# A change to a kernel

A Trainium2 kernel in raw Bass. Each change is traced through the code before it is run; then its result is given, and at the end why.

## The kernel

This version passes the check below.

~~~python
import concourse.bass as bass
from concourse import mybir
from contextlib import ExitStack
import numpy as np
P = 128
FEATURES = 27
DIM = 128
DENSE = 16
MACRO = 2 * P
N_ONE_HOT = 11
GATHER_ALL = (1, 3, 5, 7)
GROUP = 4
PIECE = 32
def feature_order(table_rows):
    one_hot = sorted(range(len(table_rows)), key=lambda f: (table_rows[f], f))[:N_ONE_HOT]
    return [f for f in range(len(table_rows)) if f not in one_hot], one_hot
def row_groups(t):
    ng = FEATURES - N_ONE_HOT
    return [(f, GROUP) for f in range(0, ng, GROUP)] + [(FEATURES - 1, 1)] * (t // 2 in GATHER_ALL)
def pair_blocks():
    return [(1, 0, 8, 0, 8, 8), (1, 0, 16, 0, 8, 16), (1, 0, 24, 0, 2, 24), (3, 8, 4, 0, 4, 4), (6, 4, 2, 0, 2, 2),
            (13, 2, 1, 0, 1, 1), (26, 1, 0, 0, 1, 1)]
def pair_rows(order):
    rows = []
    for count, step, r0, c0, height, width in pair_blocks():
        for b in range(count):
            for r in range(height):
                for c in range(width):
                    j, i = order[b * step + r0 + r + 1], order[b * step + c0 + c]
                    rows.append(max(i, j) * (max(i, j) - 1) // 2 + min(i, j))
    assert sorted(rows) == list(range(FEATURES * (FEATURES - 1) // 2))
    return rows
def build(nc, dense_t, index_t, ids_t, tables, w1, b1, w2, b2, w3, out):
    f32, f32r, i32 = mybir.dt.float32, mybir.dt.float32r, mybir.dt.int32
    ALU, ACT = mybir.AluOpType, mybir.ActivationFunctionType
    gathered, one_hot = feature_order([t.shape[0] for t in tables])
    NG, NO = len(gathered), len(one_hot)
    order = gathered + one_hot
    MACROS = ids_t.shape[0]
    LAST = MACROS - 1
    TILES = 2 * MACROS
    ROWS_P = 125
    CHUNKS = [tables[f].shape[0] // ROWS_P for f in one_hot]
    WIDTHS = sorted(set(CHUNKS))
    HID1, HID2 = w2.shape
    NJ = FEATURES - 1
    BLOCK = 32
    QUADS = P // 4
    BANK = 512
    QB = QUADS // 2
    PAIRS = FEATURES * NJ // 2
    KC = 3
    K_PAIRS = PAIRS - 2 * P
    K_LAST = K_PAIRS + DENSE + 1
    N1, N2 = HID1 // P, HID2 // P
    TG = NG // GROUP
    RING = 7
    SLOTS = 3
    HOTS = 4
    BANKS = 4
    GROUPS = [(k, 2) for k in range(0, NO - 1, 2)] + [(NO - 1, 1)]
    NGR = len(GROUPS)
    UNITS = [CHUNKS[k] // 2 for k, n in GROUPS]
    PIECES = [2 * n * MACRO // PIECE for k, n in GROUPS]
    assert NG == TG * GROUP and all(CHUNKS[k] == CHUNKS[k + n - 1] for k, n in GROUPS)
    assert all(tables[f].shape[0] == ROWS_P * c for f, c in zip(one_hot, CHUNKS)) and N2 == 2
    EARLY = NGR - 1
    looks = [(m, g) for m in range(MACROS) for g in range(NGR) if g < EARLY or m not in GATHER_ALL]
    look_no = {x: i for i, x in enumerate(looks)}
    first_unit, units = {}, 0
    for m, g in looks:
        first_unit[m, g] = units
        units += UNITS[g]
    turns = [(t, g) for t in range(TILES) for g in range(len(row_groups(t)))]
    turn_no = {x: i for i, x in enumerate(turns)}
    index_at, rows_due, columns, counts = [], [], 0, [0] * RING
    for i, (t, g) in enumerate(turns):
        index_at.append(columns)
        columns += row_groups(t)[g][1]
        counts[i % RING] += 16 * row_groups(t)[g][1]
        rows_due.append(counts[i % RING])
    bank_uses = [("look", 0, g) for g in range(EARLY)]
    for m in range(MACROS):
        for h in range(2):
            bank_uses += [("turn", 2 * m + h, g) for g in range(len(row_groups(2 * m + h)))]
            after = [(m, 4)] * (m > 0) + [(m, 5), (m + 1, 0), (m + 1, 1)] if h == 0 else [(m + 1, 2), (m + 1, 3)]
            bank_uses += [("look", *x) for x in after if x in look_no]
    use_of = {u: i for i, u in enumerate(bank_uses)}
    ctx = ExitStack()
    with ctx:
        def sb(name, shape, dt=f32):
            return ctx.enter_context(nc.sbuf_tensor(name, shape, dt))
        def sem(name):
            return ctx.enter_context(nc.semaphore(name))
        ident = sb("ident", [P, P])
        shifts = {w: sb(f"shifts{w}", [P, 2]) for w in WIDTHS}
        table_hi = [sb(f"table_hi{k}", [P, CHUNKS[k], DIM], f32r) for k in range(NO)]
        table_lo = [sb(f"table_lo{k}", [P, CHUNKS[k], DIM], f32r) for k in range(NO)]
        index = sb("index", [P, columns], i32)
        rows = [sb(f"rows{r}", [P, GROUP * DIM]) for r in range(RING)]
        id_rows = [sb(f"id_rows{s}", [P, 2 * MACRO], i32) for s in range(2)]
        shifted = [sb(f"shifted{s}", [P, max(PIECES) + 1, PIECE + 2]) for s in range(2)]
        hot = [sb(f"hot{s}", [P, (max(PIECES) + 1) * PIECE], f32r) for s in range(HOTS)]
        emb = [sb(f"emb{s}", [P, QUADS, 4, FEATURES]) for s in range(SLOTS)]
        byj = sb("byj", [P, 2, NJ, BLOCK])
        feats = sb("feats", [P, 2, PAIRS])
        feats_t = sb("feats_t", [P, KC, MACRO])
        w1_sb = sb("w1_sb", [P, KC, HID1])
        w2_sb = sb("w2_sb", [P, N1, HID2])
        b2_sb = sb("b2_sb", [P, N2])
        w3_sb = sb("w3_sb", [P, N2])
        h1 = sb("h1", [P, N1, MACRO])
        h2 = sb("h2", [P, N2, MACRO])
        ones = sb("ones", [P, 1])
        weighed_h2 = sb("weighed_h2", [P, MACRO])
        y_row = sb("y_row", [1, MACRO])
        places = [emb[2][:, :, :, :].rearrange("p q s f -> p (q s f)")[:, i * 1024:(i + 1) * 1024] for i in range(3)]
        places += [byj[:, :, :, :].rearrange("p h j i -> p (h j i)"), h1[:, :, :].rearrange("p n b -> p (n b)"),
                   w1_sb[:, :, :].rearrange("p c n -> p (c n)"), w2_sb[:, :, :].rearrange("p c n -> p (c n)")]
        PLACE = [0, 1, 2, 3, 4, 5, 6, 0, 4, 6, 5]
        coming = [places[PLACE[k]][0:ROWS_P, 0:CHUNKS[k] * DIM].rearrange("p (c d) -> p c d", c=CHUNKS[k])
                  for k in range(NO)]
        look = [ctx.enter_context(nc.psum_tensor(f"look{i}", [P, BANK], f32)) for i in range(BANKS)]
        prod = ctx.enter_context(nc.psum_tensor("prod", [P, 2, BANK], f32))
        mlp = [ctx.enter_context(nc.psum_tensor(f"mlp{i}", [P, BANK], f32)) for i in range(2)]
        tail_banks = [[mlp[1], mlp[0], mlp[0], mlp[1]], [look[0], look[1], look[2], look[3]]]
        zeroed = sem("zeroed")
        consts_made = sem("consts_made")
        pads_set = sem("pads_set")
        weights_in = sem("weights_in")
        table_in = [sem(f"table_in{k}") for k in range(NO)]
        hi_made = sem("hi_made")
        lo_made = sem("lo_made")
        index_in = sem("index_in")
        rows_in = [sem(f"rows_in{r}") for r in range(RING)]
        ids_in = [sem(f"ids_in{s}") for s in range(2)]
        ids_shifted = sem("ids_shifted")
        hot_made = sem("hot_made")
        hot_used = sem("hot_used")
        turned_rows = sem("turned_rows")
        look_read = sem("look_read")
        prod_full = sem("prod_full")
        blocks_turned = sem("blocks_turned")
        pairs_packed = sem("pairs_packed")
        dense_in = sem("dense_in")
        turned_full, turned_read = sem("turned_full"), sem("turned_read")
        l1_full, l1_read = sem("l1_full"), sem("l1_read")
        l2_full, l2_read = sem("l2_full"), sem("l2_read")
        h2_half_weighed = sem("h2_half_weighed")
        h2_weighed = sem("h2_weighed")
        l3_full, l3_read = sem("l3_full"), sem("l3_read")
        y_out = sem("y_out")
        N_WEIGHTS = KC + 4
        N_CONSTS = len(WIDTHS) + 3
        block = ctx.enter_context(nc.Block())
        @block.sync
        def _(sp):
            def load_table(k):
                if PLACE[k] in PLACE[:k]:
                    sp.wait_ge(lo_made, PLACE.index(PLACE[k]) + 1)
                rows_of = tables[one_hot[k]].rearrange("(p c) d -> p c d", c=CHUNKS[k])
                for lo, hi in ((0, 112), (112, ROWS_P)):
                    sp.dma_start(coming[k][lo:hi, :, :], rows_of[lo:hi, :, :]).then_inc(table_in[k], 16)
            def load_ids(m, g):
                if (m, g) not in look_no:
                    return
                k, n = GROUPS[g]
                use = look_no[m, g]
                if use >= 2:
                    sp.wait_ge(ids_shifted, use - 1)
                sp.dma_start(id_rows[use % 2][:, 0:n * MACRO].rearrange("p (f b) -> p f b", f=n),
                             ids_t[m:m + 1, k:k + n, :].broadcast_to([P, n, MACRO])).then_inc(ids_in[use % 2], 16)
            def load_weights():
                for c in range(KC):
                    n = P if c < KC - 1 else K_LAST - 1
                    sp.dma_start(w1_sb[0:n, c, :], w1[c * P:c * P + n, :]).then_inc(weights_in, 16)
                sp.dma_start(w1_sb[K_LAST - 1:K_LAST, KC - 1, :], b1).then_inc(weights_in, 16)
                sp.dma_start(w2_sb[:, :, :], w2.rearrange("(c p) n -> p c n", p=P)).then_inc(weights_in, 16)
                sp.dma_start(b2_sb[:, :], b2).then_inc(weights_in, 16)
                sp.dma_start(w3_sb[:, :], w3).then_inc(weights_in, 16)
            def store_y(u):
                sp.wait_ge(l3_read, u + 1)
                sp.dma_start(out[u * MACRO:(u + 1) * MACRO, :].rearrange("b o -> o b"),
                             y_row[0:1, :]).then_inc(y_out, 16)
            def store_last_y(h):
                sp.wait_ge(l3_read, LAST + h + 1)
                at = LAST * MACRO + h * P
                sp.dma_start(out[at:at + P, :].rearrange("b o -> o b"),
                             y_row[0:1, h * P:(h + 1) * P]).then_inc(y_out, 16)
            for g in range(EARLY):
                load_ids(0, g)
                load_table(2 * g)
                load_table(2 * g + 1)
            load_table(NO - 1)
            load_ids(0, EARLY)
            for g in range(NGR):
                load_ids(1, g)
            sp.wait_ge(lo_made, NO)
            load_weights()
            for m in range(2, MACROS):
                load_ids(m, 0)
                for g in range(1, NGR):
                    load_ids(m, g)
                if m >= 3:
                    store_y(m - 3)
            store_y(LAST - 2)
            store_y(LAST - 1)
            store_last_y(0)
            store_last_y(1)
            sp.wait_ge(y_out, 16 * (MACROS + 1))
        @block.gpsimd
        def _(pool):
            nc.gpsimd.memset(ident[:, :], 0.0).then_inc(zeroed, 1)
            for w in WIDTHS:
                nc.gpsimd.iota(shifts[w][:, :], pattern=[[-(w // 2), 2]], base=0, channel_multiplier=-w,
                               allow_small_or_imprecise_dtypes=True).then_inc(consts_made, 1)
            for s in range(2):
                nc.gpsimd.memset(shifted[s][:, max(PIECES), :], 0.0).then_inc(consts_made, 1)
            pool.wait_ge(zeroed, 1)
            nc.gpsimd.affine_select(out=ident[:, :], in_=ident[:, :], compare_op=ALU.not_equal, fill=1.0,
                                    base=0, pattern=[[-1, P]], channel_multiplier=1).then_inc(consts_made, 1)
            pool.wait_ge(index_in, 16)
            for use, (t, g) in enumerate(turns):
                r = use % RING
                if use >= RING:
                    pool.wait_ge(turned_rows, use - RING + 1)
                first, n = row_groups(t)[g]
                for i in range(n):
                    at = index_at[use] + i
                    nc.gpsimd.indirect_dma_start(
                        out=rows[r][:, i * DIM:(i + 1) * DIM], out_offset=None, in_=tables[order[first + i]],
                        in_offset=bass.IndirectOffsetOnAxis(ap=index[:, at:at + 1], axis=0),
                    ).then_inc(rows_in[r], 16)
        @block.tensor
        def _(pe):
            pe.wait_ge(consts_made, N_CONSTS)
            pe.wait_ge(pads_set, 3)
            def open_bank(use):
                i = use_of[use]
                if i >= BANKS:
                    pe.wait_ge(look_read, i - BANKS + 1)
                return look[i % BANKS]
            def turn_rows(t, first=0, last=None):
                for g in range(first, len(row_groups(t)) if last is None else last):
                    use = turn_no[t, g]
                    bank = open_bank(("turn", t, g))
                    pe.wait_ge(rows_in[use % RING], rows_due[use])
                    for i in range(row_groups(t)[g][1]):
                        done = nc.tensor.transpose(bank[:, i * P:(i + 1) * P], rows[use % RING][:, i * DIM:(i + 1) * DIM],
                                                   ident[:, :])
                    done.then_inc(turned_rows, 1)
            def look_up(m, g, t=None, quads=()):
                k, n = GROUPS[g]
                bank = open_bank(("look", m, g))
                if m == 0:
                    pe.wait_ge(lo_made, k + n)
                for u in range(UNITS[g]):
                    x = first_unit[m, g] + u
                    pe.wait_ge(hot_made, x + 1)
                    for part in range(2):
                        c = part * UNITS[g] + u
                        for i in range(n):
                            at = (part * n + i) * MACRO
                            seen = hot[x % HOTS][0:ROWS_P, at:at + MACRO]
                            half = bank[:, i * MACRO:(i + 1) * MACRO]
                            nc.tensor.matmul(half, table_hi[k + i][0:ROWS_P, c, :], seen,
                                             start=(c == 0 and i == 0), stop=False, skip_group_check=True)
                            last = nc.tensor.matmul(half, table_lo[k + i][0:ROWS_P, c, :], seen,
                                                    start=False, stop=(c == CHUNKS[k] - 1), skip_group_check=True)
                    last.then_inc(hot_used, 1)
                    if quads and quads[u + 1] > quads[u]:
                        products(t, quads[u], quads[u + 1])
            def products(t, lo, hi):
                if lo == 0:
                    read = use_of["turn", t, len(row_groups(t)) - 1]
                    for g in (4, 5):
                        read = max(read, use_of.get(("look", t // 2, g), 0))
                    pe.wait_ge(look_read, read + 1)
                    if t > 0:
                        pe.wait_ge(blocks_turned, t)
                e = emb[t % SLOTS]
                for q in range(lo, hi):
                    bank = prod[:, q // QB, 0:NJ * QB].rearrange("p (j q) -> p j q", q=QB)
                    for s in range(4):
                        last = nc.tensor.matmul(bank[BLOCK * s:BLOCK * s + NJ, :, q % QB],
                                                e[:, q, s, 0:NJ], e[:, q, s, 1:FEATURES],
                                                start=True, stop=True, tile_position=(0, BLOCK * s))
                if hi == QUADS:
                    last.then_inc(prod_full, 1)
            def turn_chunk(c, h, bank, at):
                n = P if c < KC - 1 else K_PAIRS
                return nc.tensor.transpose(bank[0:n, at:at + P], feats[:, h, c * P:c * P + n], ident[:, :])
            def layer1_units(bank, at, n, lo, hi):
                for c in range(KC):
                    k = P if c < KC - 1 else K_LAST
                    done = nc.tensor.matmul(bank[:, at:at + hi - lo], w1_sb[0:k, c, n * P:(n + 1) * P],
                                            feats_t[0:k, c, lo:hi], start=(c == 0), stop=(c == KC - 1))
                return done
            def layer2_units(bank, at, n, lo, hi):
                for c in range(N1):
                    done = nc.tensor.matmul(bank[:, at:at + hi - lo], w2_sb[:, c, n * P:(n + 1) * P],
                                            h1[:, c, lo:hi], start=(c == 0), stop=(c == N1 - 1))
                return done
            def turn_feats(u):
                pe.wait_ge(pairs_packed, u + 1)
                if u > 0:
                    pe.wait_ge(l2_read, u)
                for c in (0, 1):
                    for h in range(2):
                        last = turn_chunk(c, h, mlp[0], c * MACRO + h * P)
                last.then_inc(turned_full, 1)
                if u > 0:
                    pe.wait_ge(l3_read, u)
                for h in range(2):
                    last = turn_chunk(2, h, mlp[1], h * P)
                last.then_inc(turned_full, 1)
            def layer1(u, t=None):
                pe.wait_ge(turned_read, u * 2 + 2)
                pe.wait_ge(dense_in, u * 16 + 16)
                if u == 0:
                    pe.wait_ge(weights_in, 16 * N_WEIGHTS)
                for n in range(N1):
                    last = layer1_units(mlp[n // 2], (n % 2) * MACRO, n, 0, MACRO)
                    if n % 2 == 1:
                        last.then_inc(l1_full, 1)
                    if t is not None:
                        products(t, n * QUADS // N1, (n + 1) * QUADS // N1)
            def layer2(u):
                pe.wait_ge(l1_read, u * 2 + 2)
                for n in range(N2):
                    last = layer2_units(mlp[0], n * MACRO, n, 0, MACRO)
                last.then_inc(l2_full, 1)
            def layer3(u):
                pe.wait_ge(h2_weighed, u + 1)
                nc.tensor.matmul(mlp[1][0:1, 0:MACRO], ones[:, :], weighed_h2[:, :],
                                 start=True, stop=True).then_inc(l3_full, 1)
            def turn_tail(h):
                pe.wait_ge(pairs_packed, LAST + h + 1)
                for c in range(KC):
                    last = turn_chunk(c, h, tail_banks[h][0], c * P)
                last.then_inc(turned_full, 1)
            def layer1_tail(h, t=None):
                pe.wait_ge(turned_read, LAST * 2 + h + 1)
                if h == 0:
                    pe.wait_ge(dense_in, LAST * 16 + 16)
                    pe.wait_ge(l2_read, LAST)
                for n in range(N1):
                    last = layer1_units(tail_banks[h][1], n * P, n, h * P, (h + 1) * P)
                    if n == N1 - 1:
                        last.then_inc(l1_full, 1)
                    if t is not None:
                        products(t, n * QUADS // N1, (n + 1) * QUADS // N1)
            def layer2_tail(h):
                pe.wait_ge(l1_read, LAST * 2 + h + 1)
                for n in range(N2):
                    last = layer2_units(tail_banks[h][2], n * P, n, h * P, (h + 1) * P)
                last.then_inc(l2_full, 1)
            def layer3_tail(h):
                pe.wait_ge(l2_read, LAST + h + 1)
                if h == 0:
                    pe.wait_ge(l3_read, LAST)
                for c in range(N2):
                    last = nc.tensor.matmul(tail_banks[h][3][0:1, 0:P], w3_sb[:, c:c + 1], h2[:, c, h * P:(h + 1) * P],
                                            start=(c == 0), stop=(c == N2 - 1))
                last.then_inc(l3_full, 1)
            FIRST_QUADS = (0, 0, 8, 8, 16)
            THEN_QUADS = (16, 16, 24, 24, 32)
            def macro(m):
                turn_rows(2 * m)
                if m > 0:
                    look_up(m, 4)
                if (m, 5) in look_no:
                    look_up(m, 5)
                if m > 1:
                    layer3(m - 2)
                if m < LAST:
                    look_up(m + 1, 0, 2 * m, FIRST_QUADS)
                if m > 0:
                    turn_feats(m - 1)
                if m < LAST:
                    look_up(m + 1, 1, 2 * m, THEN_QUADS)
                if m > 0:
                    layer1(m - 1, 2 * m if m == LAST else None)
                turn_rows(2 * m + 1, 0, None if m < LAST else TG - 1)
                if m > 0:
                    layer2(m - 1)
                if m < LAST:
                    look_up(m + 1, 2, 2 * m + 1, FIRST_QUADS)
                    look_up(m + 1, 3, 2 * m + 1, THEN_QUADS)
            for g in range(EARLY):
                look_up(0, g)
            for m in range(MACROS):
                macro(m)
            turn_rows(TILES - 1, TG - 1)
            turn_tail(0)
            layer1_tail(0, TILES - 1)
            layer3(LAST - 1)
            layer2_tail(0)
            turn_tail(1)
            layer1_tail(1)
            layer3_tail(0)
            layer2_tail(1)
            layer3_tail(1)
        @block.scalar
        def _(act):
            def load_dense(u):
                if u > 0:
                    act.wait_ge(l1_full, u * 2)
                act.dma_start(feats_t[K_PAIRS:K_PAIRS + DENSE, KC - 1, :],
                              dense_t[:, u * MACRO:(u + 1) * MACRO]).then_inc(dense_in, 16)
            def round_table(k):
                act.wait_ge(table_in[k], 32)
                nc.scalar.copy(table_hi[k][0:ROWS_P, :, :], coming[k]).then_inc(hi_made, 1)
            def copy_turned(t, first=0, last=None):
                for g in range(first, len(row_groups(t)) if last is None else last):
                    f, n = row_groups(t)[g]
                    act.wait_ge(turned_rows, turn_no[t, g] + 1)
                    nc.scalar.copy(emb[t % SLOTS][:, :, :, f:f + n].rearrange("p q s f -> p s q f"),
                                   look[use_of["turn", t, g] % BANKS][:, 0:n * P].rearrange("p (f s q) -> p s q f", s=4, q=QUADS)
                                   ).then_inc(look_read, 1)
            def shift_ids(m, g):
                k, n = GROUPS[g]
                if (m, g) not in look_no:
                    return
                use = look_no[m, g]
                act.wait_ge(ids_in[use % 2], 16 * (use // 2 + 1))
                if use >= 2:
                    before = looks[use - 2]
                    act.wait_ge(hot_made, first_unit[before] + UNITS[before[1]])
                ids = id_rows[use % 2][0:ROWS_P, 0:n * MACRO].rearrange("p (a b) -> p a b", b=PIECE)
                for part in range(2):
                    lo, hi = part * PIECES[g] // 2, (part + 1) * PIECES[g] // 2
                    done = nc.scalar.activation(shifted[use % 2][0:ROWS_P, lo:hi, 0:PIECE], ids, ACT.Identity,
                                                bias=shifts[CHUNKS[k]][0:ROWS_P, part:part + 1])
                done.then_inc(ids_shifted, 1)
            def copy_looked_up(m, g):
                k, n = GROUPS[g]
                act.wait_ge(hot_used, first_unit[m, g] + UNITS[g])
                bank = look[use_of["look", m, g] % BANKS][:, 0:n * MACRO].rearrange("p (f b) -> p f b", f=n)
                for h in range(2):
                    done = nc.scalar.copy(
                        emb[(2 * m + h) % SLOTS][:, :, :, NG + k:NG + k + n].rearrange("p q s f -> p s q f"),
                        bank[:, :, h * P:(h + 1) * P].rearrange("p f (s q) -> p s q f", s=4))
                done.then_inc(look_read, 1)
            def relu1(u):
                for i in range(2):
                    act.wait_ge(l1_full, u * 2 + i + 1)
                    nc.scalar.activation(h1[:, 2 * i:2 * i + 2, :].rearrange("p n b -> p (n b)"),
                                         mlp[i][:, :], ACT.Relu).then_inc(l1_read, 1)
            def relu2(u):
                act.wait_ge(l2_full, u + 1)
                if u > 0:
                    act.wait_ge(h2_weighed, u)
                else:
                    act.wait_ge(weights_in, 16 * N_WEIGHTS)
                for n in range(N2):
                    done = nc.scalar.activation(h2[:, n, :], mlp[0][:, n * MACRO:(n + 1) * MACRO], ACT.Relu,
                                                bias=b2_sb[:, n:n + 1])
                done.then_inc(l2_read, 1)
            def relu1_tail(h):
                act.wait_ge(l1_full, LAST * 2 + h + 1)
                nc.scalar.activation(h1[:, :, h * P:(h + 1) * P],
                                     tail_banks[h][1][:, :].rearrange("p (n b) -> p n b", n=N1),
                                     ACT.Relu).then_inc(l1_read, 1)
            def relu2_tail(h):
                act.wait_ge(h2_weighed, LAST)
                act.wait_ge(l2_full, LAST + h + 1)
                for n in range(N2):
                    done = nc.scalar.activation(h2[:, n, h * P:(h + 1) * P], tail_banks[h][2][:, n * P:(n + 1) * P],
                                                ACT.Relu, bias=b2_sb[:, n:n + 1])
                done.then_inc(l2_read, 1)
            def macro(m):
                copy_turned(2 * m, 0, 3)
                if m > 0:
                    shift_ids(m + 1, 0)
                copy_turned(2 * m, 3)
                if m == 0:
                    round_table(NO - 1)
                else:
                    copy_looked_up(m, 4)
                shift_ids(m + 1, 1)
                if (m, 5) in look_no:
                    copy_looked_up(m, 5)
                if m < LAST:
                    shift_ids(m + 1, 2)
                    shift_ids(m + 1, 3)
                    act.wait_ge(prod_full, 2 * m + 1)
                    copy_looked_up(m + 1, 0)
                    copy_looked_up(m + 1, 1)
                if m > 0:
                    relu1(m - 1)
                    load_dense(m)
                copy_turned(2 * m + 1, 0, None if m < LAST else TG - 1)
                if m > 0:
                    relu2(m - 1)
                if m < LAST:
                    shift_ids(m + 1, 4)
                    copy_looked_up(m + 1, 2)
                    shift_ids(m + 1, 5)
                    copy_looked_up(m + 1, 3)
            act.dma_start(index[:, :], index_t).then_inc(index_in, 16)
            act.wait_ge(pads_set, 3)
            act.wait_ge(consts_made, N_CONSTS)
            load_dense(0)
            shift_ids(0, 0)
            round_table(0)
            round_table(1)
            shift_ids(0, 1)
            round_table(2)
            round_table(3)
            shift_ids(0, 2)
            round_table(4)
            round_table(5)
            copy_looked_up(0, 0)
            shift_ids(0, 3)
            round_table(6)
            round_table(7)
            copy_looked_up(0, 1)
            shift_ids(0, 4)
            round_table(8)
            round_table(9)
            copy_looked_up(0, 2)
            shift_ids(0, 5)
            copy_looked_up(0, 3)
            shift_ids(1, 0)
            copy_looked_up(0, 4)
            for m in range(MACROS):
                macro(m)
            copy_turned(TILES - 1, TG - 1)
            relu1_tail(0)
            relu2_tail(0)
            relu1_tail(1)
            relu2_tail(1)
        @block.vector
        def _(dve):
            nc.vector.memset(prod[:, :, :], 0.0).then_inc(pads_set, 1)
            nc.vector.memset(feats_t[96:P, KC - 1, :], 1.0).then_inc(pads_set, 1)
            nc.vector.memset(ones[:, :], 1.0).then_inc(pads_set, 1)
            dve.wait_ge(consts_made, N_CONSTS)
            def make_rest(k):
                dve.wait_ge(hi_made, k + 1)
                nc.vector.tensor_tensor(table_lo[k][0:ROWS_P, :, :], coming[k],
                                        table_hi[k][0:ROWS_P, :, :].bitcast(f32), ALU.subtract).then_inc(lo_made, 1)
            def make_hot(m, g, first=0, last=None):
                use = look_no[m, g]
                if first == 0:
                    dve.wait_ge(ids_shifted, use + 1)
                pieces = PIECES[g] + (1 if m > 0 else 0)
                for u in range(first, UNITS[g] if last is None else last):
                    x = first_unit[m, g] + u
                    if x >= HOTS:
                        dve.wait_ge(hot_used, x - HOTS + 1)
                    nc.vector.tensor_scalar(hot[x % HOTS][0:ROWS_P, 0:pieces * PIECE].rearrange("p (a b) -> p a b", b=PIECE),
                                            shifted[use % 2][0:ROWS_P, 0:pieces, 0:PIECE],
                                            float(u), None, ALU.is_equal).then_inc(hot_made, 1)
            def copy_feats_t(u):
                dve.wait_ge(turned_full, u * 2 + 1)
                nc.vector.tensor_copy(feats_t[:, 0:2, :].rearrange("p c b -> p (c b)"), mlp[0][:, :]).then_inc(turned_read, 1)
                dve.wait_ge(turned_full, u * 2 + 2)
                nc.vector.tensor_copy(feats_t[0:K_PAIRS, 2, :], mlp[1][0:K_PAIRS, 0:MACRO]).then_inc(turned_read, 1)
            def copy_tail(h):
                dve.wait_ge(turned_full, LAST * 2 + h + 1)
                bank = tail_banks[h][0]
                nc.vector.tensor_copy(feats_t[:, 0:2, h * P:(h + 1) * P],
                                      bank[:, 0:2 * P].rearrange("p (c b) -> p c b", c=2))
                nc.vector.tensor_copy(feats_t[0:K_PAIRS, 2, h * P:(h + 1) * P],
                                      bank[0:K_PAIRS, 2 * P:3 * P]).then_inc(turned_read, 1)
            def turn_blocks(t):
                dve.wait_ge(prod_full, t + 1)
                if t >= 2:
                    dve.wait_ge(pairs_packed, t // 2)
                nc.vector.transpose(byj[:, t % 2, :, :],
                                    prod[:, :, 0:NJ * QB].rearrange("p b (j q) -> p j b q", q=QB)
                                    ).then_inc(blocks_turned, 1)
            def pack_pairs(m, lo, hi):
                dve.wait_ge(blocks_turned, 2 * m + hi)
                if m > 0:
                    dve.wait_ge(turned_full, 2 * m)
                cells = byj[:, lo:hi, :, :].rearrange("p h j i -> p h (j i)")
                to = 0
                for count, step, r0, c0, height, width in pair_blocks():
                    at, size = r0 * BLOCK + c0, count * height * width
                    if count == 1:
                        part = byj[:, lo:hi, r0:r0 + height, c0:c0 + width]
                        packed = feats[:, lo:hi, to:to + size].rearrange("p h (r c) -> p h r c", r=height)
                    elif height == 1:
                        part = cells[:, :, at:NJ * BLOCK:step * (BLOCK + 1)]
                        packed = feats[:, lo:hi, to:to + size]
                    else:
                        span = step * (BLOCK + 1)
                        part = cells[:, :, 0:count * span].rearrange("p h (b x) -> p h b x", x=span)
                        part = part[:, :, :, r0 * BLOCK:(r0 + height) * BLOCK]
                        part = part.rearrange("p h b (r i) -> p h b r i", i=BLOCK)[:, :, :, :, c0:c0 + width]
                        packed = feats[:, lo:hi, to:to + size].rearrange("p h (b r c) -> p h b r c", b=count, r=height)
                    done = nc.vector.tensor_copy(packed, part)
                    to += size
                done.then_inc(pairs_packed, 1)
            def weigh_h2(u):
                dve.wait_ge(l2_read, u + 1)
                if u > 0:
                    dve.wait_ge(l3_full, u)
                nc.vector.tensor_scalar(weighed_h2[:, :], h2[:, 0, :], w3_sb[:, 0:1], None, ALU.mult
                                        ).then_inc(h2_half_weighed, 1)
                dve.wait_ge(h2_half_weighed, u + 1)
                nc.vector.scalar_tensor_tensor(weighed_h2[:, :], h2[:, 1, :], w3_sb[:, 1:2], weighed_h2[:, :],
                                               ALU.mult, ALU.add).then_inc(h2_weighed, 1)
            def copy_y(u):
                dve.wait_ge(l3_full, u + 1)
                if u > 0:
                    dve.wait_ge(y_out, u * 16)
                nc.vector.tensor_copy(y_row[0:1, :], mlp[1][0:1, 0:MACRO]).then_inc(l3_read, 1)
            def copy_tail_y(h):
                dve.wait_ge(l3_full, LAST + h + 1)
                if h == 0:
                    dve.wait_ge(y_out, LAST * 16)
                nc.vector.tensor_copy(y_row[0:1, h * P:(h + 1) * P], tail_banks[h][3][0:1, 0:P]).then_inc(l3_read, 1)
            def macro(m):
                if m > 0:
                    make_hot(m, 4, 3)
                else:
                    make_rest(NO - 1)
                if (m, 5) in look_no:
                    make_hot(m, 5)
                if m < LAST:
                    make_hot(m + 1, 0)
                if m > 1:
                    copy_y(m - 2)
                if m > 0:
                    pack_pairs(m - 1, 0, 2)
                if m == LAST:
                    return
                make_hot(m + 1, 1)
                if m > 0:
                    copy_feats_t(m - 1)
                make_hot(m + 1, 2, 0, 3)
                turn_blocks(2 * m)
                make_hot(m + 1, 2, 3)
                make_hot(m + 1, 3, 0, 3)
                if m > 0:
                    weigh_h2(m - 1)
                make_hot(m + 1, 3, 3)
                make_hot(m + 1, 4, 0, 3)
                turn_blocks(2 * m + 1)
            for g in range(EARLY):
                make_hot(0, g, 0, 2)
                make_rest(2 * g)
                make_rest(2 * g + 1)
                make_hot(0, g, 2)
            for m in range(MACROS):
                macro(m)
            copy_feats_t(LAST - 1)
            turn_blocks(TILES - 2)
            pack_pairs(LAST, 0, 1)
            copy_tail(0)
            weigh_h2(LAST - 1)
            turn_blocks(TILES - 1)
            pack_pairs(LAST, 1, 2)
            copy_y(LAST - 1)
            copy_tail(1)
            copy_tail_y(0)
            copy_tail_y(1)
def kernel(**inputs):
    import concourse.bacc as bacc
    from concourse.bass_utils import run_bass_kernel_spmd
    nc = bacc.Bacc("TRN2", target_bir_lowering=False, num_devices=1)
    arrays = {}
    def give(name, array):
        array = np.ascontiguousarray(array)
        arrays[f"in_{name}"] = array
        return nc.dram_tensor(f"in_{name}", array.shape, mybir.dt.from_np(array.dtype), kind="ExternalInput").ap()
    tables = [np.asarray(inputs[f"tbl_{f}"]) for f in range(FEATURES)]
    gathered, one_hot = feature_order([t.shape[0] for t in tables])
    w1 = np.asarray(inputs["W_top1"])
    pairs = FEATURES * (FEATURES - 1) // 2
    rows = pair_rows(gathered + one_hot) + list(range(pairs, w1.shape[0]))
    ids = np.asarray(inputs["ids"])
    out = nc.dram_tensor("out_0", (ids.shape[0], 1), mybir.dt.float32, kind="ExternalOutput").ap()
    ids_t = ids[:, one_hot].reshape(-1, MACRO, len(one_hot)).transpose(0, 2, 1)
    order = gathered + one_hot
    index_t = np.stack([ids[t * P:(t + 1) * P, order[f + i]] for t in range(len(ids) // P)
                        for f, n in row_groups(t) for i in range(n)], axis=1)
    build(nc, give("dense_t", np.asarray(inputs["dense_ctx"]).T), give("index_t", index_t), give("ids_t", ids_t),
          [give(f"tbl_{f}", t) for f, t in enumerate(tables)],
          give("w1", w1[rows]), give("b1", np.asarray(inputs["b_top1"]).reshape(1, -1)),
          give("w2", inputs["W_top2"]), give("b2", np.asarray(inputs["b_top2"]).reshape(-1, P).T),
          give("w3", np.asarray(inputs["W_top3"]).reshape(-1, P).T), out)
    return run_bass_kernel_spmd(nc, [arrays], core_ids=[0]).results[0]["out_0"]
~~~

## The check

Each version is built for the chip and then run in the instruction-level simulator with its race detector on. The run must end, and the outputs must be finite and agree with the reference within bounds. A version can fail by a data race, a semaphore race, a deadlock, NaN or inf, wrong values, a read of memory that it has not written, or a refusal by the build. The simulator fills memory that was never written with NaN and refuses most reads of bytes that still belong to an earlier tile.

## Change 1, to the kernel above

~~~diff
--- before.py
+++ after.py
@@ -64,8 +64,8 @@
     PIECES = [2 * n * MACRO // PIECE for k, n in GROUPS]
     assert NG == TG * GROUP and all(CHUNKS[k] == CHUNKS[k + n - 1] for k, n in GROUPS)
     assert all(tables[f].shape[0] == ROWS_P * c for f, c in zip(one_hot, CHUNKS)) and N2 == 2
-    EARLY = NGR - 1
-    looks = [(m, g) for m in range(MACROS) for g in range(NGR) if g < EARLY or m not in GATHER_ALL]
+    EARLY = 4
+    looks = [(m, g) for m in range(MACROS) for g in range(NGR) if g < NGR - 1 or m not in GATHER_ALL]
     look_no = {x: i for i, x in enumerate(looks)}
     first_unit, units = {}, 0
     for m, g in looks:
@@ -83,7 +83,7 @@
     for m in range(MACROS):
         for h in range(2):
             bank_uses += [("turn", 2 * m + h, g) for g in range(len(row_groups(2 * m + h)))]
-            after = [(m, 4)] * (m > 0) + [(m, 5), (m + 1, 0), (m + 1, 1)] if h == 0 else [(m + 1, 2), (m + 1, 3)]
+            after = [(m, 4), (m, 5), (m + 1, 0), (m + 1, 1)] if h == 0 else [(m + 1, 2), (m + 1, 3)]
             bank_uses += [("look", *x) for x in after if x in look_no]
     use_of = {u: i for i, u in enumerate(bank_uses)}
     ctx = ExitStack()
@@ -114,12 +114,14 @@
         ones = sb("ones", [P, 1])
         weighed_h2 = sb("weighed_h2", [P, MACRO])
         y_row = sb("y_row", [1, MACRO])
-        places = [emb[2][:, :, :, :].rearrange("p q s f -> p (q s f)")[:, i * 1024:(i + 1) * 1024] for i in range(3)]
+        places = [emb[2][:, :, :, :].rearrange("p q s f -> p (q s f)")[:, i * 1024:] for i in range(3)]
         places += [byj[:, :, :, :].rearrange("p h j i -> p (h j i)"), h1[:, :, :].rearrange("p n b -> p (n b)"),
                    w1_sb[:, :, :].rearrange("p c n -> p (c n)"), w2_sb[:, :, :].rearrange("p c n -> p (c n)")]
-        PLACE = [0, 1, 2, 3, 4, 5, 6, 0, 4, 6, 5]
+        PLACE = [0, 1, 2, 3, 4, 5, 6, 0, 1, 3, 2]
         coming = [places[PLACE[k]][0:ROWS_P, 0:CHUNKS[k] * DIM].rearrange("p (c d) -> p c d", c=CHUNKS[k])
                   for k in range(NO)]
+        first_ids = feats_t[0:NGR, 0:2, :].bitcast(i32).rearrange("p c b -> p (c b)")
+        first_ids_f = feats[:, :, :].rearrange("p h i -> p (h i)")[0:NGR, 0:2 * MACRO]
         look = [ctx.enter_context(nc.psum_tensor(f"look{i}", [P, BANK], f32)) for i in range(BANKS)]
         prod = ctx.enter_context(nc.psum_tensor("prod", [P, 2, BANK], f32))
         mlp = [ctx.enter_context(nc.psum_tensor(f"mlp{i}", [P, BANK], f32)) for i in range(2)]
@@ -131,8 +133,12 @@
         table_in = [sem(f"table_in{k}") for k in range(NO)]
         hi_made = sem("hi_made")
         lo_made = sem("lo_made")
+        first_index_in = sem("first_index_in")
         index_in = sem("index_in")
         rows_in = [sem(f"rows_in{r}") for r in range(RING)]
+        first_ids_in = sem("first_ids_in")
+        first_ids_cast = sem("first_ids_cast")
+        ids_spread = sem("ids_spread")
         ids_in = [sem(f"ids_in{s}") for s in range(2)]
         ids_shifted = sem("ids_shifted")
         hot_made = sem("hot_made")
@@ -166,7 +172,7 @@
                     return
                 k, n = GROUPS[g]
                 use = look_no[m, g]
-                if use >= 2:
+                if use >= NGR + 2:
                     sp.wait_ge(ids_shifted, use - 1)
                 sp.dma_start(id_rows[use % 2][:, 0:n * MACRO].rearrange("p (f b) -> p f b", f=n),
                              ids_t[m:m + 1, k:k + n, :].broadcast_to([P, n, MACRO])).then_inc(ids_in[use % 2], 16)
@@ -187,12 +193,10 @@
                 at = LAST * MACRO + h * P
                 sp.dma_start(out[at:at + P, :].rearrange("b o -> o b"),
                              y_row[0:1, h * P:(h + 1) * P]).then_inc(y_out, 16)
-            for g in range(EARLY):
-                load_ids(0, g)
-                load_table(2 * g)
-                load_table(2 * g + 1)
-            load_table(NO - 1)
-            load_ids(0, EARLY)
+            sp.dma_start(first_ids, ids_t.rearrange("m f b -> (m f b)")[0:NGR * 2 * MACRO].rearrange("(g i) -> g i", g=NGR)
+                         ).then_inc(first_ids_in, 16)
+            for k in range(NO):
+                load_table(k)
             for g in range(NGR):
                 load_ids(1, g)
             sp.wait_ge(lo_made, NO)
@@ -219,9 +223,11 @@
             pool.wait_ge(zeroed, 1)
             nc.gpsimd.affine_select(out=ident[:, :], in_=ident[:, :], compare_op=ALU.not_equal, fill=1.0,
                                     base=0, pattern=[[-1, P]], channel_multiplier=1).then_inc(consts_made, 1)
-            pool.wait_ge(index_in, 16)
+            pool.wait_ge(first_index_in, 16)
             for use, (t, g) in enumerate(turns):
                 r = use % RING
+                if (t, g) == (1, 0):
+                    pool.wait_ge(index_in, 16)
                 if use >= RING:
                     pool.wait_ge(turned_rows, use - RING + 1)
                 first, n = row_groups(t)[g]
@@ -240,6 +246,11 @@
                 if i >= BANKS:
                     pe.wait_ge(look_read, i - BANKS + 1)
                 return look[i % BANKS]
+            def spread_ids(g):
+                if g >= 2:
+                    pe.wait_ge(ids_shifted, g - 1)
+                nc.tensor.matmul(prod[:, g % 2, :], ident[0:NGR, g:g + 1].broadcast_to([NGR, P]), first_ids_f,
+                                 start=True, stop=True).then_inc(ids_spread, 1)
             def turn_rows(t, first=0, last=None):
                 for g in range(first, len(row_groups(t)) if last is None else last):
                     use = turn_no[t, g]
@@ -278,6 +289,8 @@
                     pe.wait_ge(look_read, read + 1)
                     if t > 0:
                         pe.wait_ge(blocks_turned, t)
+                    else:
+                        pe.wait_ge(ids_shifted, NGR)
                 e = emb[t % SLOTS]
                 for q in range(lo, hi):
                     bank = prod[:, q // QB, 0:NJ * QB].rearrange("p (j q) -> p j q", q=QB)
@@ -367,8 +380,7 @@
             THEN_QUADS = (16, 16, 24, 24, 32)
             def macro(m):
                 turn_rows(2 * m)
-                if m > 0:
-                    look_up(m, 4)
+                look_up(m, 4)
                 if (m, 5) in look_no:
                     look_up(m, 5)
                 if m > 1:
@@ -387,8 +399,12 @@
                 if m < LAST:
                     look_up(m + 1, 2, 2 * m + 1, FIRST_QUADS)
                     look_up(m + 1, 3, 2 * m + 1, THEN_QUADS)
+            pe.wait_ge(first_ids_cast, 1)
+            spread_ids(0)
+            spread_ids(1)
             for g in range(EARLY):
                 look_up(0, g)
+                spread_ids(g + 2)
             for m in range(MACROS):
                 macro(m)
             turn_rows(TILES - 1, TG - 1)
@@ -423,11 +439,15 @@
                 if (m, g) not in look_no:
                     return
                 use = look_no[m, g]
-                act.wait_ge(ids_in[use % 2], 16 * (use // 2 + 1))
+                if m > 0:
+                    act.wait_ge(ids_in[use % 2], 16 * ((use - NGR) // 2 + 1))
+                else:
+                    act.wait_ge(ids_spread, g + 1)
                 if use >= 2:
                     before = looks[use - 2]
                     act.wait_ge(hot_made, first_unit[before] + UNITS[before[1]])
-                ids = id_rows[use % 2][0:ROWS_P, 0:n * MACRO].rearrange("p (a b) -> p a b", b=PIECE)
+                ids = id_rows[use % 2][:, :] if m > 0 else prod[:, g % 2, :]
+                ids = ids[0:ROWS_P, 0:n * MACRO].rearrange("p (a b) -> p a b", b=PIECE)
                 for part in range(2):
                     lo, hi = part * PIECES[g] // 2, (part + 1) * PIECES[g] // 2
                     done = nc.scalar.activation(shifted[use % 2][0:ROWS_P, lo:hi, 0:PIECE], ids, ACT.Identity,
@@ -471,13 +491,14 @@
                 done.then_inc(l2_read, 1)
             def macro(m):
                 copy_turned(2 * m, 0, 3)
-                if m > 0:
+                if m == 0:
+                    round_table(NO - 1)
+                else:
                     shift_ids(m + 1, 0)
                 copy_turned(2 * m, 3)
                 if m == 0:
-                    round_table(NO - 1)
-                else:
-                    copy_looked_up(m, 4)
+                    shift_ids(m + 1, 0)
+                copy_looked_up(m, 4)
                 shift_ids(m + 1, 1)
                 if (m, 5) in look_no:
                     copy_looked_up(m, 5)
@@ -498,7 +519,8 @@
                     copy_looked_up(m + 1, 2)
                     shift_ids(m + 1, 5)
                     copy_looked_up(m + 1, 3)
-            act.dma_start(index[:, :], index_t).then_inc(index_in, 16)
+            act.dma_start(index[:, 0:NG], index_t[:, 0:NG]).then_inc(first_index_in, 16)
+            act.dma_start(index[:, NG:], index_t[:, NG:]).then_inc(index_in, 16)
             act.wait_ge(pads_set, 3)
             act.wait_ge(consts_made, N_CONSTS)
             load_dense(0)
@@ -518,12 +540,10 @@
             copy_looked_up(0, 1)
             shift_ids(0, 4)
             round_table(8)
+            copy_looked_up(0, 2)
             round_table(9)
-            copy_looked_up(0, 2)
             shift_ids(0, 5)
             copy_looked_up(0, 3)
-            shift_ids(1, 0)
-            copy_looked_up(0, 4)
             for m in range(MACROS):
                 macro(m)
             copy_turned(TILES - 1, TG - 1)
@@ -536,6 +556,8 @@
             nc.vector.memset(prod[:, :, :], 0.0).then_inc(pads_set, 1)
             nc.vector.memset(feats_t[96:P, KC - 1, :], 1.0).then_inc(pads_set, 1)
             nc.vector.memset(ones[:, :], 1.0).then_inc(pads_set, 1)
+            dve.wait_ge(first_ids_in, 16)
+            nc.vector.tensor_copy(first_ids_f, first_ids).then_inc(first_ids_cast, 1)
             dve.wait_ge(consts_made, N_CONSTS)
             def make_rest(k):
                 dve.wait_ge(hi_made, k + 1)
@@ -641,7 +663,7 @@
                 make_hot(m + 1, 3, 3)
                 make_hot(m + 1, 4, 0, 3)
                 turn_blocks(2 * m + 1)
-            for g in range(EARLY):
+            for g in range(NGR - 1):
                 make_hot(0, g, 0, 2)
                 make_rest(2 * g)
                 make_rest(2 * g + 1)
~~~

### Trace

1. Hunks in order.
 - `EARLY = 4`; `looks` keeps its contents by using `NGR - 1`.
 - `bank_uses`: look (0,4) moves from before the turns of t=0 to after them.
 - `places`: the `emb[2]` slices run to the end. `PLACE` moves tables 8, 9, 10 to places 1, 3, 2.
 - New views: `first_ids` (in `feats_t`) and `first_ids_f` (in `feats`).
 - New semaphores: `first_index_in`, `first_ids_in`, `first_ids_cast`, `ids_spread`.
 - SP: the `load_ids` wait starts at use 8; one DMA brings the first ids; tables load in order.
 - Pool: two index waits.
 - PE: `spread_ids` writes `prod`; `products(0)` gets a wait; `look_up(0,4)` moves into `macro(0)`.
 - ACT: `shift_ids` reads `prod` when m=0 and rebases `ids_in`. Macro and prelude are reordered, and the index DMA is split.
 - DVE: a cast is added; the prelude loop bound is `NGR - 1`.

2. Sizes. NO=11, so NGR=6. The `(n b)` view of a 512-column bank in `relu1_tail` gives HID1/P=4, and `h1` has 4*256=1024 elements per partition. The old placement put table 8 in `h1` and table 9 in `w2_sb` (4*256=1024), so each has at most 8 chunks. Tables 0 to 2 and 7 also fitted 1024. `emb[2]` has 32*4*27=3456 elements: place 1 starts at 1024, and place 2 starts at 2048 with 1408 left. `byj` has 2*26*32=1664. Does table 10 fit 1408? It fits up to 11 chunks, hence 10 when even. The old place, `w1_sb`, held 1536, so 12 chunks cannot be excluded from the print: the table sizes are not in it. The widened slice makes sense for 10 chunks (1280). This is a small residual risk.

3. Are the reused places free? `sp.wait_ge(lo_made, PLACE.index(PLACE[k]) + 1)` gives 1, 2, 4, 3 for k=7, 8, 9, 10. Their former holders are 0, 1, 3, 2. `make_rest` reads `coming[k]` last, and it waited for `hi_made`, so ACT's read is finished too. Place 1 holds at most 1024 elements from 1024, which leaves place 2 untouched. Each count names the right holder.

4. Who overwrites the late tables? Table 10 lies in `emb[2]`, which `copy_looked_up(1, 0)` writes first. It waits for `hot_used` of (1,0). PE reaches that only after `look_up(0,5)` waited `lo_made` 11. Table 9 lies in `byj`, written by `turn_blocks(0)` after `prod_full` 1, which PE raises after `look_up(0,4)` waited `lo_made` 10. Weights load after `lo_made` 11. These are ordered.

5. First ids. The DMA fills `feats_t[0:6, 0:2, :]` with 6*512 int32. Row g holds features 2g and 2g+1 of macro 0; row 5 holds feature 10 and then macro 1's feature 0, which is unused since n=1. The memset touches partitions 96 up, and `load_dense(0)` touches partitions 95 to 110 of chunk 2: both disjoint. DVE waits `first_ids_in` 16, then casts to 512 of the 702 columns of `feats`. PE waits `first_ids_cast` 1 and, earlier, `consts_made` and `pads_set` 3.

6. `spread_ids(g)`: the stationary operand is column g of the identity, rows 0:6, repeated 128 times; the moving operand is [6,512] fp32. Output row p is id row g: 512 fp32, one bank. ids below about 1500 times 1.0, plus zeros, keep their value. This repeating read pattern on the stationary fp32 operand, along its one free dim, is forbidden nowhere in the Trainium skill, which does not say more. Dim 0 steps one row.

7. Can PE overwrite a bank of `prod` while ACT reads it? At g=2 it waits `ids_shifted` 1, at g=3 it waits 2, and at g=5 it waits 4: each time the shift of g-2 is complete. ACT waits `ids_spread` g+1. When ACT reads bank 0, PE may write bank 1, which the Trainium skill (PSUM page) says does not collide. `products(0)` waits `ids_shifted` 6, covering both banks.

8. Do ids left in `prod` harm results? The memset had cleared partitions 26 to 31 of each block; now ids sit there. After the transpose they become i=26..31 in `byj`. `pair_blocks` selects i up to 25 only, so finite leftovers are never packed. The products use `start=True`, hence they overwrite the valid cells.

9. Is `feats` still read by PE when `pack_pairs(0)` writes it? That waits `blocks_turned` 2, behind `prod_full`, behind PE's products, which come after `spread_ids(5)`; matmuls complete in order. `ids_shifted` also links the two. `feats_t` is rewritten by `copy_feats_t(0)`, after `turned_full` 1 and long after the cast. Closed.

10. `id_rows`: uses 6 and 7 are the first users of each slot. Use 8 waits `ids_shifted` 7, so use 6 was shifted. The target on `ids_in` is 16, 16, 32 for uses 6, 7, 8, one DMA in flight per semaphore. A middle use, 21, expects 16*(15//2+1)=128; slot 1 then has had uses 7,9,...,21, eight loads, 128. Agreed.

11. Prelude progress. Shift (0,2) needs `ids_spread` 3, after `look_up(0,0)`, which needs `lo_made` 2; rounds 0 and 1 precede. Shift (0,3) needs `look_up(0,1)` with `lo_made` 4: rounds 2 and 3 precede. Shift (0,4) needs `look_up(0,2)` with 6, and rounds 4 and 5 precede. Shift (0,5) needs `look_up(0,3)` with 8, and rounds 6 and 7 precede. `hot_made` targets 4, 8, 12, 16 come from DVE loops whose `hot_used` needs (at most 12 for x=15) are met by PE looks already free to run.

12. Macro 0. Bank uses: looks 0..3, turns 4..7, look (0,4)=8, (0,5)=9, (1,0)=10, (1,1)=11. ACT increments `look_read` in that same order. `look_up(0,4)` waits 5, given by `copy_turned(0)` group 0. `round_table(NO-1)` follows three turned copies, available since turns wait only 1..4. Shift (1,0) waits `hot_made` 20, and DVE x=19 needs `hot_used` 16, from look (0,3). Shift (1,1) waits for all of hot (0,5), which PE's `look_up(0,5)` serves at `look_read` 6. Shift (1,2) needs hot (1,0); PE's products at u=1 need `look_read` 10, and ACT raised it in `copy_looked_up(0,5)` just before. Shift (1,3) needs hot (1,1), with bank use 11 at `look_read` 8. No cycle appears. SP's load for use 10 waits `ids_shifted` 9, shift (1,2), which needs no weights.

13. Index. Tile 0 has four groups of 4, so columns 0 to 15, exactly `0:NG`; turn (1,0) starts at column 16 and waits `index_in` 16. Last macro: `shift_ids(m + 1, ...)` returns as absent, and (LAST,4) is read and looked up as before. The final products wait on the same uses.

14. Weighing. SBUF is unchanged and PSUM stays at 8 banks. The riskiest new access is the spread into `prod` followed by products of tile 0; `pe.wait_ge(ids_shifted, NGR)` closes it. What remains is table 10's size against 1408 and the repeated stationary operand. The forecast is a pass.

Verdict before the run: it passes the check (chance of passing: 86 in 100).

### Result

The version passed the check.

## Why change 1 passed

A near version failed with a semaphore race:

~~~text
SemaphoreRace: Pool (I-193) waits for semaphore $117 index_in >= 16, which can be met by Activation (I-5439) (incremented it to 16) and also by Activation (I-5440) (incremented it to 32): on hardware the wait may pass after either.
~~~

From that version to this one:

~~~diff
--- before.py
+++ after.py
@@ -134,4 +134,5 @@
         hi_made = sem("hi_made")
         lo_made = sem("lo_made")
+        first_index_in = sem("first_index_in")
         index_in = sem("index_in")
         rows_in = [sem(f"rows_in{r}") for r in range(RING)]
@@ -223,9 +224,9 @@
             nc.gpsimd.affine_select(out=ident[:, :], in_=ident[:, :], compare_op=ALU.not_equal, fill=1.0,
                                     base=0, pattern=[[-1, P]], channel_multiplier=1).then_inc(consts_made, 1)
-            pool.wait_ge(index_in, 16)
+            pool.wait_ge(first_index_in, 16)
             for use, (t, g) in enumerate(turns):
                 r = use % RING
                 if (t, g) == (1, 0):
-                    pool.wait_ge(index_in, 32)
+                    pool.wait_ge(index_in, 16)
                 if use >= RING:
                     pool.wait_ge(turned_rows, use - RING + 1)
@@ -519,6 +520,6 @@
                     shift_ids(m + 1, 5)
                     copy_looked_up(m + 1, 3)
-            for lo, hi in ((0, NG), (NG, columns)):
-                act.dma_start(index[:, lo:hi], index_t[:, lo:hi]).then_inc(index_in, 16)
+            act.dma_start(index[:, 0:NG], index_t[:, 0:NG]).then_inc(first_index_in, 16)
+            act.dma_start(index[:, NG:], index_t[:, NG:]).then_inc(index_in, 16)
             act.wait_ge(pads_set, 3)
             act.wait_ge(consts_made, N_CONSTS)
~~~

The fault of the near version shows the easiest place to break this: splitting one index load into two DMAs while Pool waits for the first part alone. There both DMAs, issued from Activation with nothing between them, incremented `index_in` by 16, and Pool waited `pool.wait_ge(index_in, 16)`. The message says that wait can be met by I-5439 and also by I-5440. The Trainium skill's page on DMA gives the chip's reason: up to 16 engines post their increments separately, so increments of the second DMA can fill the count before the first has landed. Gathers of tile 0 could then read index columns not yet there.

This version gives each part its own count. Columns `0:NG` raise `first_index_in`, and `pool.wait_ge(first_index_in, 16)` needs that DMA's whole 16. The rest raise `index_in`, waited for at turn (1, 0), whose first column is 16. The near version's later wait for 32 asked for the full total; only the partial wait is blamed.

The other risky access is the spread of ids through `prod`. `spread_ids(g)` waits `ids_shifted` g-1 before reusing a bank, and `products(0)` waits `ids_shifted` 6 before overwriting either. With look (0,4) moved after the turns of tile 0, ACT still raises `look_read` in the order of `bank_uses`.

The trace in hindsight. Steps 7 and 12 carried the pass, and recounting gives the same waits: `ids_shifted` 1, 2 and 4 for g = 2, 3 and 5, and `look_read` 5, 6, 10 and 8. Step 13 is thin: it checks that tile 0 uses columns 0 to 15 and that turn (1, 0) waits `index_in` 16, but never asks whether another DMA could meet either wait, which is the near version's fault. The pass settles for the simulator and build the two doubts left in step 14: table 10 fits the 1408 elements of its place, and the repeated stationary operand is accepted. Step 2 rested there on table sizes that are not printed.

To carry over. When one DMA is split so that a consumer can start on the first part, check that its partial wait is on a semaphore the second part does not increment, or that the second part's increment is ordered after that wait or after the first part's increments, because two DMAs in flight can both feed a shared count.
